# A change to a kernel

A Trainium2 kernel in raw Bass. Each change is traced through the code before it is run; then its result is given, and at the end why.

## The inputs

The reference program's inputs, by name, type and shape:

~~~text
L0_attn_x: float32 [16, 256, 128]
L0_attn_qkv_w: float32 [128, 384]
L0_attn_qkv_b: float32 [384]
L0_attn_out_w: float32 [128, 128]
L0_attn_out_b: float32 [128]
L0_attn_g_attn: float32 [128]
L0_attn_b_attn: float32 [128]
L0_attn_g1: float32 [128]
L0_attn_b1: float32 [128]
L0_attn_g2: float32 [128]
L0_attn_b2: float32 [128]
L0_attn_w_ctx: float32 [128, 128]
L0_attn_w_x: float32 [128, 128]
L0_attn_b_inl: float32 [128]
L0_attn_ff_w1: float32 [128, 512]
L0_attn_ff_b1: float32 [512]
L0_attn_ff_w2: float32 [512, 128]
L0_attn_ff_b2: float32 [128]
L0_ffn_up: float32 [8, 256, 128]
L0_ffn_gate: float32 [8, 256, 128]
L0_ffn_down: float32 [8, 128, 256]
L0_ffn_router: float32 [8, 128]
L0_ffn_w_up_s: float32 [256, 128]
L0_ffn_w_gate_s: float32 [256, 128]
L0_ffn_w_down_s: float32 [128, 256]
L0_c: float32 [16, 128]
L0_wmod: float32 [128, 768]
L1_attn_Wp: float32 [128, 40]
L1_attn_bp: float32 [40]
L1_attn_Wv: float32 [128, 128]
L1_attn_Wo: float32 [128, 128]
L1_ffn_router_w: float32 [128, 8]
L1_ffn_up_w: float32 [7, 128, 512]
L1_ffn_gate_w: float32 [7, 128, 512]
L1_ffn_down_w: float32 [7, 512, 128]
L1_ffn_shared_up_w: float32 [128, 512]
L1_ffn_shared_gate_w: float32 [128, 512]
L1_ffn_shared_down_w: float32 [512, 128]
L1_c: float32 [16, 128]
L1_wmod: float32 [128, 768]
~~~

## The kernel

This version passes the check below. Parts that the changes do not touch are left out, as marked.

~~~python
import concourse.bass as bass
from concourse import mybir
from contextlib import ExitStack
FP32 = mybir.dt.float32
BF16 = mybir.dt.bfloat16
ALU = mybir.AluOpType
ACT = mybir.ActivationFunctionType
AX_X = mybir.AxisListType.X
P = 128
BATCH, SEQ, D = 16, 256, 128
TOK = BATCH * SEQ
CH = 512
NCH = TOK // CH
BPC = CH // SEQ
HEADS0, HD0 = 16, 8
HEADS1, HD1, DEPTH = 8, 16, 5
LEAVES = 2 ** DEPTH
FF = 512
STEPS, DT = 8, 0.1
EPS = 1e-5
E0, HID0 = 8, 256
E1, HID1, R1 = 7, 512, 8
ALPHA = 2.0
TILES = TOK // P
SLOTS = TILES + 7
ROW = D + 2
RING = 6
SQ = P // 32
def adaln_kernel(nc, a):
    ctx = ExitStack()
    with ctx:
        def sb(name, shape, dt=FP32):
            return ctx.enter_context(nc.sbuf_tensor(name, shape, dt))
        def sem(name):
            return ctx.enter_context(nc.semaphore(name))
        X = sb("X", [P, TOK])
        H = sb("H", [P, TILES * ROW])
        N = sb("N", [P, TOK])
        ATT = sb("ATT", [P, TOK])
        XS = sb("XS", [P, TOK])
        V = N
        ident = sb("ident", [P, P])
        identb = sb("identb", [P, P], BF16)
        center = sb("center", [P, P])
        meanm = sb("meanm", [P, P])
        maskqk = sb("maskqk", [P, P], BF16)
        maskkq = sb("maskkq", [P, P], BF16)
        qmask = sb("qmask", [P, 4])
        prefix = sb("prefix", [P, P])
        before = sb("before", [P, P])
        ones = sb("ones", [P, P])
        rank = sb("rank", [P, 8])
        upto = sb("upto", [P, 8, 8])
        tile_starts = sb("tile_starts", [P, 40])
        tile_ids = sb("tile_ids", [P, 40])
        token_ids = sb("token_ids", [P, TILES], mybir.dt.int32)
        wqkv = sb("wqkv", [P, 3 * D])
        wout = sb("wout", [P, D])
        wctx = sb("wctx", [P, D])
        wx = sb("wx", [P, D])
        wxs = sb("wxs", [P, D])
        w1 = sb("w1", [P, FF])
        w2 = sb("w2", [P, FF // P, D])
        cols = sb("cols", [P, 16])
        b1c = sb("b1c", [P, FF // P])
        vb = sb("vb", [P, 2, D])
        cT = sb("cT", [P, 2, BATCH])
# ... lines 68 to 78 left out
        VAW = 2 * HEADS0 * 32 + 32
# ... lines 80 to 95 left out
        vones = sb("vones", [P, 56])
        mx = sb("mx", [P, 2, 4, 4])
        mxr = sb("mxr", [P, 2, 4, 4])
        mxs = sb("mxs", [P, 2, P], BF16)
# ... lines 100 to 109 left out
        def table(x, n):
            return x[:, n * 256:(n + 1) * 256].rearrange("p (t e) -> p t e", e=8)
# ... lines 112 to 122 left out
        sorted_rows = [nc.dram_tensor(f"sorted_rows{l}", (SLOTS * P, ROW), FP32) for l in range(2)]
        token_rows = [nc.dram_tensor(f"token_rows{l}", (TOK + SLOTS * P, D), FP32) for l in range(2)]
        PS = ctx.enter_context(nc.psum_tensor("PS", [P, 8, CH], FP32))
        C_QB, C_KB, C_OUTB, C_GA, C_BA, C_G1, C_B1, C_G2, C_B2, C_INL, C_FB2 = range(11)
        def col(n):
            return cols[:, n:n + 1]
        ld_x, ld_c, ld_a, ld_b, ld_m0, ld_l1, ld_m1 = [sem(f"ld_{n}") for n in ("x", "c", "a", "b", "m0", "l1", "m1")]
        credit = sem("credit")
        mod_silu, mod_ps, mod_step = sem("mod_silu"), sem("mod_ps"), sem("mod_step")
        ln_cen, ln_sq, ln_var, ln_lv, ln_rs, ln_xn, ln_out = [sem("ln_" + n) for n in ("cen", "sq", "var", "lv", "rs", "xn", "out")]
        a_qkps, a_q, a_vps, a_va = [sem("a_" + n) for n in ("qkps", "q", "vps", "va")]
        a_s, a_mx, a_st, a_sp, a_mt, a_m = [sem("a_" + n) for n in ("s", "mx", "st", "sp", "mt", "m")]
# ... lines 135 to 142 left out
        RS = [{n: sem(f"r{l}_{n}") for n in (
# ... lines 144 to 154 left out
        LN_PSC, LN_PSV = 0, 4
        A_PST, A_PSO, A_PSM = 4, 6, 7
        A_UNITS = 8 * BATCH
        A_LAG = 11
        A_STEPS = 8 * (BATCH + 2)
        B_PSO = 6
        LN_EXP = "natural_log_exp_and_others"
        LN_MODA0, LN_ATTN, LN_G1, LN_G2, LN_MODB0, LN_MODA1, LN_MODB1 = range(7)
        LNO = 4
        LD_M0 = 11 * 16
        MOE = [dict(l=0, E=E0, NH=HID0 // P, HID=HID0, up=up0, gate=gate0, down=down0, rw=rw0, cap=E0 - 1, ln=LN_MODB0),
               dict(l=1, E=E1, NH=HID1 // P, HID=HID1, up=up1, gate=gate1, down=down1, rw=rw1, cap=E1 - 1, ln=LN_MODB1)]
        LOADS = [(SLOTS - r + RING - 1) // RING for r in range(RING)]
        @block.sync
        def _(sp):
# ... lines 170 to 175 left out
            for dst, src in ((wqkv, a["wqkv"]), (wout, a["wout"]), (vb, a["vb"]), (qmask, a["qmask"]),
                             (ident, a["ident"]), (identb, a["identb"]), (maskqk, a["maskqk"]),
                             (maskkq, a["maskkq"])):
                sp.dma_start(dst[...], src).then_inc(ld_a, 16)
            for dst, src in ((wctx, a["wctx"]), (wx, a["wx"]), (w1, a["w1"]), (w2, a["w2"]), (b1c, a["b1c"])):
# ... lines 181 to 196 left out
            def tiles(l):
                q = RS[l]
                sp.wait_ge(q["dispatched"], 16 * TILES)
                for k in range(SLOTS):
                    r = k % RING
                    if k >= RING:
                        sp.wait_ge(q["xk"], k - RING + 1)
                        sp.wait_ge(q["y"], k - RING + 1)
                        sp.wait_ge(q["sent"][r], k // RING * 16)
                    sp.dma_start(slot_in[:, r, :], sorted_rows[l][k * P:(k + 1) * P, :]).then_inc(q["load"][r], 16)
            def returned(l):
                q = RS[l]
                sp.wait_ge(q["s_x"], NCH)
                for r in range(RING):
                    sp.wait_ge(q["sent"][r], 16 * LOADS[r])
                for n in range(4):
                    sp.dma_start(N[:, 2 * n * CH:2 * (n + 1) * CH].rearrange("p (n d) -> p n d", d=D),
                                 token_rows[l][2 * n * CH:2 * (n + 1) * CH, :].rearrange("(n p) d -> p n d", p=P)
                                 ).then_inc(r_rows[n], 16)
# ... lines 216 to 225 left out
        def _(pe):
            def ln(call, src, ready=None, between=None):
                def centre(k):
                    if ready:
                        ready(k)
                    pe.wait_ge(ln_xn, 8 * call + k + 1)
                    nc.tensor.matmul(PS[:, LN_PSC + k % 4, :], center[:, :], src[:, k * CH:(k + 1) * CH],
                                     start=True, stop=True).then_inc(ln_cen, 1)
                centre(0)
                centre(1)
                for k in range(NCH):
                    t = 8 * call + k
                    pe.wait_ge(ln_sq, t + 1)
                    pe.wait_ge(ln_lv, t + 1)
                    nc.tensor.matmul(PS[:, LN_PSV + k % 2, :], meanm[:, :], sqb[:, k % 4, :],
                                     start=True, stop=True).then_inc(ln_var, 1)
                    if k + 2 < NCH:
                        centre(k + 2)
                    if between:
                        between(k)
            pe.wait_ge(ld_c, 80)
            pe.wait_ge(mod_silu, 1)
            for l in range(2):
                for m in range(6):
                    c = (l * 6 + m) * BATCH
                    last = nc.tensor.matmul(PS[:, 7, c:c + BATCH], wmod[:, l, m * D:(m + 1) * D], sc[:, l, :],
                                            start=True, stop=True)
            last.then_inc(mod_ps, 1)
            pe.wait_ge(ld_x, 64)
            pe.wait_ge(credit, 2)
            ln(LN_MODA0, X)
            ln(LN_ATTN, H, lambda k: pe.wait_ge(ln_out, LNO + k + 1))
            pe.wait_ge(ln_out, LNO + 16)
            pe.wait_ge(ld_a, 128)
            pe.wait_ge(mod_step, 6)
            mask_qk = maskqk[:, :].rearrange("p (o k) -> p o k", o=1).to_broadcast([P, 2, P])
            mask_kq = maskkq[:, :].rearrange("p (o k) -> p o k", o=1).to_broadcast([P, 2, P])
            def project_qk(b):
                if b == 1:
                    pe.wait_ge(a_q, 1)
                elif b:
                    pe.wait_ge(a_m, b - 1)
                x = N[:, b * SEQ:(b + 1) * SEQ]
                nc.tensor.matmul(PS[:, A_PSM, 0:SEQ], wqkv[:, 0:D], x, start=True, stop=True)
                nc.tensor.matmul(PS[:, A_PSM, SEQ:2 * SEQ], wqkv[:, D:2 * D], x, start=True, stop=True).then_inc(a_qkps, 1)
            def project_v(b):
                if b + 1 < BATCH:
                    pe.wait_ge(a_q, b + 2)
                else:
                    pe.wait_ge(a_m, b)
                for n in range(2):
                    m = nc.tensor.matmul(PS[:, A_PSM, n * D:(n + 1) * D], N[:, b * SEQ + n * P:b * SEQ + (n + 1) * P],
                                         wqkv[:, 2 * D:3 * D], start=True, stop=True)
                m.then_inc(a_vps, 1)
            def transpose_maxima(b):
                pe.wait_ge(a_sp, b + 1)
                pe.wait_ge(a_va, b + 1)
                if b >= 2:
                    pe.wait_ge(a_att, b - 1)
                for n, block in enumerate((0, 1, 1)):
                    m = nc.tensor.matmul(PS[:, A_PSM, n * P:(n + 1) * P], mxs[:, block, :], identb[:, :],
                                         start=True, stop=True)
                m.then_inc(a_mt, 1)
            def out_project(b):
                pe.wait_ge(a_on, b + 1)
                if b + 2 < BATCH:
                    pe.wait_ge(a_va, b + 3)
                elif b == BATCH - 2:
                    pe.wait_ge(a_m, BATCH)
                elif b == BATCH - 1:
                    pe.wait_ge(a_att, b)
                nc.tensor.matmul(PS[:, A_PSM, SEQ:2 * SEQ], wout[:, :], ao[:, :], start=True, stop=True).then_inc(a_pj, 1)
            def row_masks(t):
                if t >= 2:
                    pe.wait_ge(a_mx, t - 1)
                for n in range(2):
                    nc.tensor.matmul(PS[:, 2 * (t % 2) + n, P:3 * P].rearrange("p (o k) -> p o k", o=2), identb[:, :],
                                     mask_qk, start=True, stop=True)
            def row_scores(t, low):
                b, g = t // 8, t % 8 // 2
                for n in range(2):
                    j = 2 * (t % 2) + n
                    r = slice(32 * j, 32 * j + 32)
                    if low:
                        m = nc.tensor.matmul(PS[:, j, SEQ:SEQ + P], qm[r, b % 3, g, 0:P], kf[r, b % 3, 0:P],
                                             start=False, stop=True, skip_group_check=True)
                    else:
                        m = nc.tensor.matmul(PS[:, j, 0:SEQ], qm[r, b % 3, g, P:SEQ], kf[r, b % 3, :],
                                             start=False, stop=True, skip_group_check=True)
                if low:
                    m.then_inc(a_s, 1)
            def minus_maxima(v):
                b, g, pair = v // 8, v % 8 // 2, (2 * (v % 2), 2 * (v % 2) + 1)
                if v % 8 == 0:
                    pe.wait_ge(a_m, b + 1)
                if v:
                    pe.wait_ge(a_p, v)
                for j in pair:
                    r = slice(32 * j, 32 * j + 32)
                    nc.tensor.matmul(PS[:, A_PST + j % 2, 0:3 * P], selb[r, g, :], mrow[r, b % 2, :], start=True, stop=True)
            def key_scores(v, high):
                b, g = v // 8, v % 8 // 2
                for n in range(2):
                    j = 2 * (v % 2) + n
                    r = slice(32 * j, 32 * j + 32)
                    if high:
                        m = nc.tensor.matmul(PS[:, A_PST + n, SEQ:SEQ + P], kf[r, b % 3, P:SEQ], qm[r, b % 3, g, P:SEQ],
                                             start=False, stop=True, skip_group_check=True)
                    else:
                        m = nc.tensor.matmul(PS[:, A_PST + n, 0:SEQ], kf[r, b % 3, 0:P], qm[r, b % 3, g, :],
                                             start=False, stop=True, skip_group_check=True)
                if high:
                    m.then_inc(a_t, 1)
            def sums(w):
                b, g = w // 4, w % 4
                pe.wait_ge(a_cut, 2 * w + 2)
                if g == 0 and b:
                    pe.wait_ge(a_on, b)
                for k in range(2):
                    for j in range(4):
                        m = nc.tensor.matmul(PS[32 * j:32 * j + 32, A_PSO, SEQ + P * k:2 * SEQ],
                                             vones[:, 24 - HD0 * g:56 - HD0 * g], pw[:, w % 2, j, SEQ * k:SEQ + P * k],
                                             start=(g == 0 and k == 0), stop=True, skip_group_check=True,
                                             tile_position=(0, 32 * j))
                m.then_inc(a_sm, 1)
            def weigh(w):
                b, g = w // 4, w % 4
                if g == 0:
                    pe.wait_ge(a_va, b + 1)
                if g == 3:
                    pe.wait_ge(a_ln, b + 1)
                for k in range(2):
                    for j in range(4):
                        o = b % 2 * VAW + (HEADS0 * k + 4 * j + g) * 32 + 24 - HD0 * g
                        m = nc.tensor.matmul(PS[32 * j:32 * j + 32, A_PSO, P * k:SEQ], region[:, o:o + 32],
                                             pw[:, w % 2, j, SEQ * k:SEQ + P * k], start=False, stop=True,
                                             skip_group_check=True, tile_position=(0, 32 * j))
                m.then_inc(a_av, 1)
            project_qk(0)
            for t in range(A_STEPS):
                b, u, v = t // 8, t % 8, t - A_LAG
                rows_on, keys_on = t < A_UNITS, 0 <= v < A_UNITS
                if u == 0 and b < BATCH:
                    pe.wait_ge(a_q, b + 1)
                if rows_on:
                    row_masks(t)
                if keys_on:
                    minus_maxima(v)
                if rows_on:
                    row_scores(t, False)
                if keys_on:
                    key_scores(v, False)
                if rows_on:
                    row_scores(t, True)
                if keys_on:
                    key_scores(v, True)
                if v % 2 == 0 and 0 <= v // 2 - 1 < 4 * BATCH:
                    sums(v // 2 - 1)
                if v % 2 == 1 and 0 <= v // 2 - 1 < 4 * BATCH:
                    weigh(v // 2 - 1)
                if u == 1 and 1 <= b <= BATCH:
                    transpose_maxima(b - 1)
                if u == 3 and b + 1 < BATCH:
                    project_qk(b + 1)
                if u == 6 and b < BATCH:
                    project_v(b)
                if u == 7 and b >= 2:
                    out_project(b - 2)
            pe.wait_ge(a_h, BATCH)
# ... lines 395 to 398 left out
            for q in range(STEPS * NCH):
                half, n, k = q // (4 * STEPS), q // 4 % STEPS, q % 4
                s = slice((4 * half + k) * CH, (4 * half + k + 1) * CH)
                if n == 0:
                    if half:
                        pe.wait_ge(i_u, q - 3)
                    nc.tensor.matmul(PS[:, k, :], wctx[:, :], ATT[:, s], start=True, stop=False)
                    nc.tensor.matmul(PS[:, k, :], wxs[:, :], XS[:, s], start=False, stop=True).then_inc(i_p, 1)
                else:
                    pe.wait_ge(i_v, q - 3)
                    nc.tensor.matmul(PS[:, k, :], wxs[:, :], V[:, s], start=False, stop=True,
                                     skip_group_check=True).then_inc(i_p, 1)
            pe.wait_ge(i_h, NCH)
            ln(LN_G2, H)
# ... lines 413 to 448 left out
                def shared_in(j):
                    x = N[:, j // NH * CH:(j // NH + 1) * CH]
                    h = slice(j % NH * P, (j % NH + 1) * P)
                    pe.wait_ge(q["s_silu"], j + 1)
                    nc.tensor.matmul(PS[:, j % 2, :], gate[:, E, h], x, start=True, stop=True).then_inc(q["s_gate"], 1)
                    pe.wait_ge(q["s_hidden"], j + 1)
                    nc.tensor.matmul(PS[:, 2 + j % 2, :], up[:, E, h], x, start=True, stop=True).then_inc(q["s_up"], 1)
                def shared_out(j):
                    t, hb = j // NH, j % NH
                    pe.wait_ge(q["s_hidden"], j + 3)
                    if hb == 0 and t >= 2:
                        pe.wait_ge(q["s_x"], t - 1)
                    m = nc.tensor.matmul(PS[:, 4 + t % 2, :], down[:, E, hb, :], rsb[:, j % 2, :],
                                         start=(hb == 0), stop=(hb == NH - 1))
                    if hb == NH - 1:
                        m.then_inc(q["s_sum"], 1)
# ... lines 465 to 474 left out
                def first_column(k):
                    return pe.value_load(eid[0:1, k:k + 1], min_val=0, max_val=c["cap"] * HID)
                def turn(k):
                    r = k % RING
                    pe.wait_ge(q["load"][r], (k // RING + 1) * 16)
                    if k:
                        pe.wait_ge(q["xf"], k)
                    nc.tensor.transpose(PS[:, 7, 0:P], slot_in[:, r, 0:D], ident[:, :]).then_inc(q["xk"], 1)
                def gate_up(k, e):
                    b = k % 2
                    pe.wait_ge(q["xf"], k + 1)
                    if k >= 2:
                        pe.wait_ge(q["silu"], k - 1)
                    nc.tensor.matmul(PS[:, b, 0:HID], xnb[:, b, 0:P], gate_f[:, bass.ds(e, HID)],
                                     start=True, stop=True).then_inc(q["gate"], 1)
                    if k >= 2:
                        pe.wait_ge(q["hidden"], k - 1)
                    nc.tensor.matmul(PS[:, 2 + b, 0:HID], xnb[:, b, 0:P], up_f[:, bass.ds(e, HID)],
                                     start=True, stop=True).then_inc(q["up"], 1)
                def turn_hidden(k):
                    b = k % 2
                    pe.wait_ge(q["hidden"], k + 1)
                    if k >= 2:
                        pe.wait_ge(q["hf"], k - 1)
                    for n in range(NH):
                        m = nc.tensor.transpose(PS[:, 4 + b, n * P:(n + 1) * P], rsb[:, b, n * P:(n + 1) * P], ident[:, :])
                    m.then_inc(q["ht"], 1)
                def sum_down(k, e):
                    b = k % 2
                    pe.wait_ge(q["hf"], k + 1)
                    if k:
                        pe.wait_ge(q["y"], k)
                    for n in range(NH):
                        m = nc.tensor.matmul(PS[:, 6, 0:D], rsb[:, 2 + b, n * P:(n + 1) * P],
                                             down_f[:, bass.ds(e + n * D, D)], start=(n == 0), stop=(n == NH - 1))
                    m.then_inc(q["down"], 1)
# ... lines 511 to 526 left out
            def turn_back(l, k):
                q = RS[l]
                pe.wait_ge(r_rows[k // 2], 16 * l + 16)
                if k >= 2:
                    pe.wait_ge(q["x"], k - 1)
                for n in range(4):
                    m = nc.tensor.transpose(PS[:, 6 + k % 2, n * P:(n + 1) * P], N[:, k * CH + n * P:k * CH + (n + 1) * P],
                                            ident[:, :])
                m.then_inc(q["back"], 1)
# ... lines 536 to 538 left out
            def residual_ready(k):
                pe.wait_ge(RS[0]["x"], k + 1)
                if k + 2 < NCH:
                    turn_back(0, k + 2)
# ... lines 543 to 547 left out
            def project_zv(b):
                if b:
                    pe.wait_ge(b_va, b)
                for n in range(2):
                    x = N[:, b * SEQ + n * P:b * SEQ + (n + 1) * P]
                    nc.tensor.matmul(PS[:, 4, n * 40:(n + 1) * 40], x, wp[:, :], start=True, stop=True)
                    last = nc.tensor.matmul(PS[:, 4, (1 + n) * D:(2 + n) * D], x, wv1[:, :], start=True, stop=True)
                last.then_inc(b_zv, 1)
            def transpose_leaves(b):
                pe.wait_ge(b_lv, b + 1)
                if b:
                    pe.wait_ge(b_lw, b)
                for g in range(2):
                    for n in range(2):
                        h = n * HEADS1 + 4 * g
                        last = nc.tensor.transpose(PS[:, 5, g * SEQ + n * P:g * SEQ + (n + 1) * P],
                                                   levels[DEPTH][:, h:h + 4, :].rearrange("p h l -> p (h l)"), ident[:, :])
                last.then_inc(b_lt, 1)
            def prefix_sums(b):
                pe.wait_ge(b_lf, b + 1)
                nc.tensor.matmul(PS[:, 5, :], prefix[:, :], lf[:, b % 2, :, :].rearrange("p g t -> p (g t)"),
                                 start=True, stop=True).then_inc(b_w, 1)
# ... lines 570 to 607 left out
            def out_project1(b):
                pe.wait_ge(b_on, b + 1)
                nc.tensor.matmul(PS[:, B_PSO + b % 2, 0:SEQ], wo1[:, :], ao[:, :], start=True, stop=True).then_inc(b_pj, 1)
# ... lines 611 to 635 left out
        def _(act):
# ... lines 637 to 643 left out
            def ln(call, between=None):
                def square(k):
                    act.wait_ge(ln_cen, 8 * call + k + 1)
                    nc.scalar.activation(sqb[:, k % 4, :], PS[:, LN_PSC + k % 4, :], ACT.Square).then_inc(ln_sq, 1)
                square(0)
                square(1)
                for k in range(NCH):
                    t = 8 * call + k
                    act.wait_ge(ln_var, t + 1)
                    nc.scalar.activation(rsb[:, k % 4, :], PS[:, LN_PSV + k % 2, :], ACT.Ln, bias=EPS).then_inc(ln_lv, 1)
                    if k + 2 < NCH:
                        square(k + 2)
                    act.wait_ge(ln_lv, t + 3)
                    nc.scalar.activation(rsb[:, k % 4, :], rsb[:, k % 4, :], ACT.Exp, scale=-0.5).then_inc(ln_rs, 1)
                    if between:
                        between(k)
# ... lines 660 to 663 left out
            def queries(b):
                act.wait_ge(a_qkps, b + 1)
                if b >= 3:
                    act.wait_ge(a_t, 8 * (b - 2))
            def query(b, g):
                m = nc.scalar.activation(qm[:, b % 3, g, :], PS[:, A_PSM, 0:SEQ], ACT.Identity, bias=qbm[:, g:g + 1],
                                         scale=qmask[:, g:g + 1])
                if g == 3:
                    m.then_inc(a_q, 1)
            def keys(b):
                nc.scalar.activation(kf[:, b % 3, :], PS[:, A_PSM, SEQ:2 * SEQ], ACT.Identity, bias=col(C_KB))
            def copy_maxima(b):
                act.wait_ge(a_mt, b + 1)
                if b >= 2:
                    act.wait_ge(a_t, 8 * (b - 1))
                nc.scalar.activation(mrow[:, b % 2, :], PS[:, A_PSM, 0:3 * P], ACT.Copy).then_inc(a_m, 1)
            def exps(v):
                w, j = v // 2, 2 * (v % 2)
                act.wait_ge(a_t, v + 1)
                if w >= 2:
                    act.wait_ge(a_av, w - 1)
                nc.scalar.activation(pw[:, w % 2, j:j + 2, :], PS[:, A_PST:A_PST + 2, 0:3 * P], ACT.Exp).then_inc(a_p, 1)
            def invert_sums(b):
                act.wait_ge(a_sm, 4 * b + 4)
                if b:
                    act.wait_ge(a_on, b)
                nc.scalar.activation(rec[:, :], PS[:, A_PSO, SEQ:2 * SEQ], ACT.Ln).then_inc(a_ln, 1)
                act.wait_ge(a_ln, b + 1)
                nc.scalar.activation(rec[:, :], rec[:, :], ACT.Exp, scale=-1.0).then_inc(a_rec, 1)
            def add_bias(b):
                act.wait_ge(a_pj, b + 1)
                nc.scalar.activation(ATT[:, b * SEQ:(b + 1) * SEQ], PS[:, A_PSM, SEQ:2 * SEQ], ACT.Identity,
                                     bias=col(C_OUTB)).then_inc(a_att, 1)
            act.wait_ge(mod_step, 6)
            queries(0)
            keys(0)
# ... lines 700 to 737 left out
                def keep_rows(k):
                    act.wait_ge(q["xt"], k + 1)
                    nc.scalar.activation(rows[l][:, 4 * k:4 * k + 4, 0:D], PS[:, 7, :].rearrange("p (n d) -> p n d", d=D),
                                         ACT.Copy).then_inc(q["xt_sb"], 1)
# ... lines 742 to 751 left out
                def copy_x(k):
                    act.wait_ge(q["xk"], k + 1)
                    nc.scalar.activation(xnb[:, k % 2, 0:P], PS[:, 7, 0:P], ACT.Copy).then_inc(q["xf"], 1)
                def silu(k):
                    b = k % 2
                    act.wait_ge(q["gate"], k + 1)
                    if k >= 2:
                        act.wait_ge(q["hidden"], k - 1)
                    nc.scalar.activation(sqb[:, b, 0:HID], PS[:, b, 0:HID], ACT.Silu).then_inc(q["silu"], 1)
                def weight(k):
                    r = k % RING
                    act.wait_ge(q["down"], k + 1)
                    if k >= RING:
                        act.wait_ge(q["sent"][r], k // RING * 16)
                    nc.scalar.activation(slot_out[:, r, :], PS[:, 6, 0:D], ACT.Copy,
                                         scale=slot_in[:, r, D + 1:D + 2]).then_inc(q["y"], 1)
# ... lines 768 to 780 left out
            def exp_z(b):
                act.wait_ge(b_z, b + 1)
                nc.scalar.activation(ez[:, :], zb[:, :], ACT.Exp, scale=-1.0).then_inc(b_ez, 1)
            def copy_sums(b):
                act.wait_ge(b_w, b + 1)
                nc.scalar.activation(lw[:, b % 2, :, :].rearrange("p g t -> p (g t)"), PS[:, 5, :], ACT.Copy).then_inc(b_lw, 1)
            def exps_wave(w):
                for i in range(2):
                    act.wait_ge(b_s, 2 * w + i + 1)
                    nc.scalar.activation(pw[:, w % 2, 2 * i:2 * i + 2, :], PS[:, 2 * i:2 * i + 2, 0:3 * P], ACT.Exp,
                                         scale=1.0 / DEPTH).then_inc(b_p, 1)
            def invert_sums1(b):
                act.wait_ge(b_av, 2 * b + 2)
                for j in range(4):
                    half, c = 64 * (j % 2), SEQ * (j // 2)
                    last = nc.scalar.activation(rec[32 * j:32 * j + 32, :], PS[half + 32:half + 64, B_PSO + b % 2, c:c + SEQ], ACT.Ln)
                last.then_inc(b_ln, 1)
                act.wait_ge(b_ln, b + 1)
                nc.scalar.activation(rec[:, :], rec[:, :], ACT.Exp, scale=-1.0).then_inc(b_rec, 1)
# ... lines 800 to 814 left out
        def _(dve):
# ... lines 816 to 822 left out
            dve.wait_ge(mod_ps, 1)
            nc.vector.tensor_copy(mod[:, :, :, :].rearrange("p l m b -> p (l m b)"), PS[:, 7, 0:12 * BATCH]).then_inc(mod_step, 1)
            dve.wait_ge(mod_step, 1)
            for l in range(2):
                for n, m in ((0, 2), (1, 5)):
                    nc.vector.tensor_scalar(gsg[:, 2 * l + n, :], mod[:, l, m, :], 0.0, 2.0, ALU.is_ge, ALU.mult)
                    nc.vector.scalar_tensor_tensor(out=gab[:, 2 * l + n, :], in0=mod[:, l, m, :], scalar=-1.0,
                                                   in1=mod[:, l, m, :], op0=ALU.mult, op1=ALU.max)
                for m in (1, 4):
                    last = nc.vector.tensor_scalar(mod[:, l, m, :], mod[:, l, m, :], 1.0, None, ALU.add)
            last.then_inc(mod_step, 1)
            dve.wait_ge(mod_step, 2)
            nc.vector.tensor_scalar(gab[:, :, :], gab[:, :, :], 0.25, None, ALU.max)
            nc.vector.tensor_scalar(gsg[:, :, :], gsg[:, :, :], -1.0, None, ALU.add).then_inc(mod_step, 1)
            dve.wait_ge(mod_step, 3)
            nc.vector.tensor_tensor(gab[:, :, :], gsg[:, :, :], gab[:, :, :], ALU.mult).then_inc(mod_step, 1)
            dve.wait_ge(mod_step, 4)
            def ln(call, dst, scale, shift, ahead=None, between=None):
                def settle_chunk(k):
                    dve.wait_ge(ln_xn, 8 * call + k + 5)
                    if scale.shape[1] == 1:
                        m = nc.vector.tensor_scalar(dst[:, k * CH:(k + 1) * CH], xnb[:, k % 4, :], scale, shift,
                                                    ALU.mult, ALU.add)
                    else:
                        for b in range(BPC):
                            n = k * BPC + b
                            m = nc.vector.tensor_scalar(dst[:, n * SEQ:(n + 1) * SEQ], xnb[:, k % 4, b * SEQ:(b + 1) * SEQ],
                                                        scale[:, n:n + 1], shift[:, n:n + 1], ALU.mult, ALU.add)
                    m.then_inc(ln_out, 1)
                for k in range(NCH):
                    t = 8 * call + k
                    if ahead:
                        ahead(k)
                    dve.wait_ge(ln_rs, t + 1)
                    dve.wait_ge(ln_out, t + 1)
                    nc.vector.tensor_tensor(xnb[:, k % 4, :], PS[:, LN_PSC + k % 4, :], rsb[:, k % 4, :],
                                            ALU.mult).then_inc(ln_xn, 1)
                    if k:
                        settle_chunk(k - 1)
                    if between:
                        between(k)
                settle_chunk(NCH - 1)
            ln(LN_MODA0, H, mod[:, 0, 1, :], mod[:, 0, 0, :])
            ln(LN_ATTN, N, col(C_GA), col(C_BA))
            dve.wait_ge(ld_a, 128)
            nc.vector.tensor_scalar(selb[:, :, :], qmask[:, :].rearrange("p (g o) -> p g o", o=1).to_broadcast([P, 4, P]),
                                    0.0, None, ALU.is_gt).then_inc(mod_step, 1)
            nc.vector.tensor_scalar(qbm[:, :], qmask[:, :], col(C_QB), None, ALU.mult).then_inc(mod_step, 1)
            def maxima(t):
                g, j, s = t % 8 // 2, 2 * (t % 2), 2 * (t % 2)
                dve.wait_ge(a_s, t + 1)
                nc.vector.reduce_max(mx[:, 1, j:j + 2, g], PS[:, s:s + 2, 0:SEQ], AX_X, negate=True)
                nc.vector.reduce_max(mx[:, 0, j:j + 2, g], PS[:, s:s + 2, SEQ:SEQ + P], AX_X, negate=True).then_inc(a_mx, 1)
            def split_maxima(b):
                parts = mxs[:, :, :].rearrange("p n (j g s) -> p n j g s", j=4, s=HD0)
                dve.wait_ge(a_mx, 8 * b + 8)
                if b:
                    dve.wait_ge(a_mt, b)
                nc.vector.tensor_copy(parts[:, :, :, :, 0], mx[:, :, :, :]).then_inc(a_st, 1)
                dve.wait_ge(a_st, 3 * b + 1)
                nc.vector.tensor_tensor(mxr[:, :, :, :], mx[:, :, :, :], parts[:, :, :, :, 0], ALU.subtract).then_inc(a_st, 1)
                nc.vector.tensor_tensor(parts[:, :, :, :, 1], mx[:, :, :, :], parts[:, :, :, :, 0],
                                        ALU.subtract).then_inc(a_st, 1)
                dve.wait_ge(a_st, 3 * b + 3)
                nc.vector.tensor_tensor(parts[:, :, :, :, 2], mxr[:, :, :, :], parts[:, :, :, :, 1],
                                        ALU.subtract).then_inc(a_sp, 1)
            def values(b):
                o = b % 2 * VAW
                dve.wait_ge(a_vps, b + 1)
                if b >= 2:
                    dve.wait_ge(a_av, 4 * (b - 1))
                nc.vector.tensor_tensor(region[:, o:o + 2 * HEADS0 * 32].rearrange("p (k c) -> p k c", c=32)[:, :, 24:32],
                                        PS[:, A_PSM, 0:2 * D].rearrange("p (k d) -> p k d", d=HD0),
                                        vb[:, :, :].rearrange("p n (h d) -> p (n h) d", d=HD0), ALU.add).then_inc(a_va, 1)
            def normalise(b):
                dve.wait_ge(a_rec, b + 1)
                dve.wait_ge(a_av, 4 * b + 4)
                if b:
                    dve.wait_ge(a_pj, b)
                nc.vector.tensor_tensor(ao[:, :], PS[:, A_PSO, 0:SEQ], rec[:, :], ALU.mult).then_inc(a_on, 1)
            dve.wait_ge(va_ones, 4)
            for t in range(A_STEPS):
                b, u = t // 8, t % 8
                if t < A_UNITS:
                    maxima(t)
                if u == 4 and b >= 2:
                    normalise(b - 2)
                if u == 6 and b < BATCH:
                    values(b)
                if u == 7 and b < BATCH:
                    split_maxima(b)
            dve.wait_ge(ld_b, 80)
            nc.vector.tensor_scalar(wxs[:, :], wx[:, :], DT * DT, None, ALU.mult).then_inc(i_w, 1)
            nc.vector.tensor_scalar(g1s[:, :], cols[:, C_G1:C_B1 + 1], 1.0 / (DT * DT), None, ALU.mult).then_inc(i_w, 1)
            dve.wait_ge(i_w, 2)
            ln(LN_G1, XS, g1s[:, 0:1], g1s[:, 1:2])
            def step_of(q):
                return q // (4 * STEPS), q // 4 % STEPS, q % 4
            def drive(q):
                half, n, k = step_of(q)
                s = slice((4 * half + k) * CH, (4 * half + k + 1) * CH)
                dve.wait_ge(i_u, q + 1)
                if n:
                    dve.wait_ge(i_x, q - 3)
                m = nc.vector.scalar_tensor_tensor(out=PS[:, 4 + k, :] if n else V[:, s], in0=XS[:, s], scalar=-DT * DT,
                                                   in1=PS[:, 4 + k, :], op0=ALU.mult, op1=ALU.add)
                m.then_inc(i_d if n else i_v, 1)
            def velocity(q):
                half, n, k = step_of(q)
                s = slice((4 * half + k) * CH, (4 * half + k + 1) * CH)
                if n:
                    dve.wait_ge(i_d, half * 4 * (STEPS - 1) + 4 * (n - 1) + k + 1)
                    nc.vector.scalar_tensor_tensor(out=V[:, s], in0=V[:, s], scalar=1.0 - DT, in1=PS[:, 4 + k, :],
                                                   op0=ALU.mult, op1=ALU.add).then_inc(i_v, 1)
            def settle(c):
                s = slice(c * CH, (c + 1) * CH)
                dve.wait_ge(i_x, c // 4 * 4 * STEPS + 4 * (STEPS - 1) + c % 4 + 1)
                nc.vector.scalar_tensor_tensor(out=H[:, s], in0=XS[:, s], scalar=DT * DT, in1=H[:, s],
                                               op0=ALU.mult, op1=ALU.add).then_inc(i_h, 1)
            for q in range(STEPS * NCH):
                if q == 4 * STEPS:
# ... lines 944 to 954 left out
            with dve.Fori(0, NCH // 2) as i:
                for k in range(2):
                    t = i * 2 + k
                    dve.wait_ge(f_y, t + 2)
                    nc.vector.scalar_tensor_tensor(out=H[:, bass.ds(t * CH, CH)], in0=PS[:, 4 + k, :], scalar=col(C_FB2),
                                                   in1=H[:, bass.ds(t * CH, CH)], op0=ALU.add, op1=ALU.add).then_inc(f_hy, 1)
                    dve.wait_ge(f_hy, t + 3)
                    for b in range(BPC):
# ... lines 963 to 967 left out
            def gated(l, n, ps):
                return nc.vector.scalar_tensor_tensor(out=X[:, n * SEQ:(n + 1) * SEQ], in0=ps,
                                                      scalar=gab[:, 2 * l + 1, n:n + 1], in1=X[:, n * SEQ:(n + 1) * SEQ],
                                                      op0=ALU.mult, op1=ALU.add)
            def moe(c):
                E, NH, HID, l, q = c["E"], c["NH"], c["HID"], c["l"], RS[c["l"]]
                def keep_rows(k):
                    dve.wait_ge(q["xt"], k + 1)
                    nc.vector.tensor_copy(rows[l][:, 4 * k:4 * k + 4, 0:D],
                                          PS[:, 7, :].rearrange("p (n d) -> p n d", d=D)).then_inc(q["xt_sb"], 1)
# ... lines 978 to 985 left out
                def shared_next(n):
                    for j in range(todo[0], min(todo[0] + n, NCH * NH)):
                        dve.wait_ge(q["s_silu"], j + 3)
                        dve.wait_ge(q["s_up"], j + 1)
                        nc.vector.tensor_tensor(rsb[:, j % 2, :], sqb[:, j % 2, :], PS[:, 2 + j % 2, :],
                                                ALU.mult).then_inc(q["s_hidden"], 1)
                        if j and j % NH == 0:
                            add_shared(j // NH - 1)
                    todo[0] += n
                def add_shared(t):
                    dve.wait_ge(q["s_sum"], t + 1)
                    for b in range(BPC):
                        m = gated(l, t * BPC + b, PS[:, 4 + t % 2, b * SEQ:(b + 1) * SEQ])
                    m.then_inc(q["s_x"], 1)
                done = [0]
                def link(ins):
                    done[0] += 1
                    ins.then_inc(q["step"], 1)
                    dve.wait_ge(q["step"], done[0])
                def over(x, shape):
                    return x.to_broadcast(shape)
                def last_axis(x):
                    return x.rearrange("p (n o) -> p n o", o=1)
# ... lines 1009 to 1064 left out
                nc.vector.tensor_scalar(eid[:, :], small[:, 0, :], float(c["cap"]), float(HID), ALU.min,
                                        ALU.mult).then_inc(q["pos"], 1)
                shared_next(NCH * NH - todo[0])
                add_shared(NCH - 1)
                def gate_hidden(k):
                    b = k % 2
                    dve.wait_ge(q["silu"], k + 1)
                    dve.wait_ge(q["up"], k + 1)
                    if k >= 2:
                        dve.wait_ge(q["ht"], k - 1)
                    nc.vector.tensor_tensor(rsb[:, b, 0:HID], sqb[:, b, 0:HID], PS[:, 2 + b, 0:HID],
                                            ALU.mult).then_inc(q["hidden"], 1)
                def copy_hidden(k):
                    b = k % 2
                    dve.wait_ge(q["ht"], k + 1)
                    if k >= 2:
                        dve.wait_ge(q["down"], k - 1)
                    nc.vector.tensor_copy(rsb[:, 2 + b, 0:HID], PS[:, 4 + b, 0:HID]).then_inc(q["hf"], 1)
# ... lines 1083 to 1087 left out
            def add_routed(l, k):
                dve.wait_ge(RS[l]["back"], k + 1)
                for b in range(BPC):
                    m = gated(l, k * BPC + b, PS[:, 6 + k % 2, b * SEQ:(b + 1) * SEQ])
                m.then_inc(RS[l]["x"], 1)
# ... lines 1093 to 1098 left out
            def values1(b):
                dve.wait_ge(b_zv, b + 1)
                nc.vector.tensor_tensor(zb[:, :], PS[:, 4, 0:80], bp[:, :, :].rearrange("p n z -> p (n z)"), ALU.add).then_inc(b_z, 1)
                for g in range(2):
                    last = nc.vector.tensor_copy(
                        va1[:, b % 4, :, g::2, HD1 * g:HD1 * (g + 1)],
                        PS[:, 4, D:3 * D].rearrange("p (n h d) -> p n h d", n=2, d=HD1)[:, :, g::2, :])
                last.then_inc(b_va, 1)
            def leaves(b):
                dve.wait_ge(b_ez, b + 1)
                L = b * 6
                nc.vector.tensor_scalar(ez[:, :], ez[:, :], 1.0, None, ALU.add).then_inc(b_st, 1)
                dve.wait_ge(b_st, L + 1)
                e = ez[:, :].rearrange("p (h d o) -> p h d o", d=DEPTH, o=1)
                nc.vector.reciprocal(pq[:, :, :, 0:1], e).then_inc(b_st, 1)
                dve.wait_ge(b_st, L + 2)
                nc.vector.tensor_scalar(pq[:, :, :, 1:2], pq[:, :, :, 0:1], -1.0, 1.0, ALU.mult, ALU.add).then_inc(b_st, 1)
                for d in range(2, DEPTH + 1):
                    dve.wait_ge(b_st, L + d + 1)
# ... lines 1118 to 1124 left out
            def copy_leaves(b):
                dve.wait_ge(b_lt, b + 1)
                nc.vector.tensor_copy(lf[:, b % 2, :, :].rearrange("p g t -> p (g t)"), PS[:, 5, :]).then_inc(b_lf, 1)
            def normalise1(b):
                dve.wait_ge(b_rec, b + 1)
                for j in range(4):
                    half, c = 64 * (j % 2), SEQ * (j // 2)
                    last = nc.vector.tensor_tensor(ao[32 * j:32 * j + 32, :], PS[half:half + 32, B_PSO + b % 2, c:c + SEQ],
                                                   rec[32 * j:32 * j + 32, :], ALU.mult)
                last.then_inc(b_on, 1)
            def residual1(b):
                dve.wait_ge(b_pj, b + 1)
                s = slice(b * SEQ, (b + 1) * SEQ)
                nc.vector.scalar_tensor_tensor(out=X[:, s], in0=PS[:, B_PSO + b % 2, 0:SEQ], scalar=gab[:, 2, b:b + 1],
                                               in1=X[:, s], op0=ALU.mult, op1=ALU.add).then_inc(b_x, 1)
            dve.wait_ge(va_ones, 7)
            values1(0)
# ... lines 1142 to 1162 left out
        def _(pool):
            def cut(v):
                w, j = v // 2, 2 * (v % 2)
                pool.wait_ge(a_p, v + 1)
                x = pw[:, w % 2, j:j + 2, :]
                for k in range(2):
                    m = nc.gpsimd.affine_select(x[:, :, SEQ * k:SEQ * k + P], x[:, :, SEQ * k:SEQ * k + P], [[0, 2], [1, P]],
                                                ALU.is_ge, 0.0, base=0, channel_multiplier=-1)
                m.then_inc(a_cut, 1)
            def residual(b):
                pool.wait_ge(a_att, b + 1)
                s = slice(b * SEQ, (b + 1) * SEQ)
                nc.gpsimd.tensor_tensor(H[:, s], H[:, s], ATT[:, s], ALU.add).then_inc(a_h, 1)
            def clear_values(x, count, width):
                nc.gpsimd.memset(x, 0.0).then_inc(va_ones, 1)
                for g in range(32 // width):
                    pool.wait_ge(va_ones, count + 1)
                    nc.gpsimd.memset(x[:, :, :, g::32 // width, 32 + width * g:32 + width * (g + 1)], 1.0).then_inc(va_ones, 1)
# ... lines 1181 to 1185 left out
            for v in range(A_UNITS):
                cut(v)
                if v % 8 == 6 and v > 16:
                    residual(v // 8 - 2)
            residual(BATCH - 2)
            residual(BATCH - 1)
            for q in range(STEPS * NCH):
                c = 4 * (q // (4 * STEPS)) + q % 4
                s = slice(c * CH, (c + 1) * CH)
                pool.wait_ge(i_v, q + 1)
                nc.gpsimd.tensor_tensor(XS[:, s], XS[:, s], V[:, s], ALU.add).then_inc(i_x, 1)
            def moe(c):
                l, q = c["l"], RS[c["l"]]
# ... lines 1199 to 1203 left out
                def send(k):
                    r = k % RING
                    pool.wait_ge(q["y"], k + 1)
                    nc.gpsimd.indirect_dma_start(
                        token_rows[l][:, :], bass.IndirectOffsetOnAxis(slot_in[:, r, D:D + 1].bitcast(mybir.dt.int32), 0),
                        slot_out[:, r, :], None).then_inc(q["sent"][r], 16)
# ... lines 1210 to 1215 left out
def kernel(**inputs):
    import numpy as np
    import ml_dtypes
    import concourse.bacc as _bacc
    from concourse.bass_utils import run_bass_kernel_spmd as _run
    g = {k: np.asarray(v) for k, v in inputs.items()}
    f = np.float32
    nc = _bacc.Bacc("TRN2", target_bir_lowering=False, num_devices=1)
    arr = {}
    arr["xT"] = g["L0_attn_x"].reshape(TOK, D).T
    arr["cT"] = np.stack([g["L0_c"].T, g["L1_c"].T], 1)
    arr["wmod"] = np.stack([g["L0_wmod"], g["L1_wmod"]], 1)
    names = ["L0_attn_out_b", "L0_attn_g_attn", "L0_attn_b_attn", "L0_attn_g1", "L0_attn_b1", "L0_attn_g2",
             "L0_attn_b2", "L0_attn_b_inl", "L0_attn_ff_b2"]
    qb = g["L0_attn_qkv_b"].reshape(3, D)
    arr["cols"] = np.stack([qb[0], qb[1]] + [g[n] for n in names] + [np.zeros(D, f)] * 5, 1)
    arr["center"] = (np.eye(D) - 1.0 / D).astype(f)
    arr["meanm"] = np.full((D, D), 1.0 / D, f)
    arr["ident"] = np.eye(P, dtype=f)
    arr["identb"] = np.eye(P).astype(ml_dtypes.bfloat16)
    q, k = np.arange(P)[:, None], np.arange(P)[None, :]
    arr["maskqk"] = np.where(k > q, -1e30, 0.0).astype(ml_dtypes.bfloat16)
    arr["maskkq"] = np.where(k < q, -1e30, 0.0).astype(ml_dtypes.bfloat16)
    arr["qmask"] = np.where((np.arange(P)[:, None] % 32) // HD0 == np.arange(4)[None, :], HD0 ** -0.5, 0.0).astype(f)
    arr["vb"] = np.broadcast_to(qb[2], (P, 2, D))
    arr["wqkv"] = g["L0_attn_qkv_w"]
    arr["wout"] = g["L0_attn_out_w"]
    arr["wctx"] = g["L0_attn_w_ctx"]
    arr["wx"] = g["L0_attn_w_x"]
    arr["w1"] = g["L0_attn_ff_w1"]
    arr["w2"] = g["L0_attn_ff_w2"].reshape(FF // P, P, D).transpose(1, 0, 2)
    arr["b1c"] = g["L0_attn_ff_b1"].reshape(FF // P, P).T
    up = np.concatenate([g["L0_ffn_up"], g["L0_ffn_w_up_s"][None]], 0)
    gate = np.concatenate([g["L0_ffn_gate"], g["L0_ffn_w_gate_s"][None]], 0)
    down = np.concatenate([g["L0_ffn_down"], g["L0_ffn_w_down_s"][None]], 0)
    arr["up0"] = up.transpose(2, 0, 1)
    arr["gate0"] = gate.transpose(2, 0, 1)
    arr["down0"] = down.reshape(E0 + 1, D, HID0 // P, P).transpose(3, 0, 2, 1)
    arr["rw0"] = g["L0_ffn_router"].T
    up = np.concatenate([g["L1_ffn_up_w"], g["L1_ffn_shared_up_w"][None]], 0)
    gate = np.concatenate([g["L1_ffn_gate_w"], g["L1_ffn_shared_gate_w"][None]], 0)
    down = np.concatenate([g["L1_ffn_down_w"], g["L1_ffn_shared_down_w"][None]], 0)
    arr["up1"] = up.transpose(1, 0, 2)
    arr["gate1"] = gate.transpose(1, 0, 2)
# ... lines 1260 to 1265 left out
    x = np.arange(LEAVES)[:, None] ^ np.arange(LEAVES)[None, :]
    arr["prefix"] = np.kron(np.eye(SQ), np.sum([x < 2 ** n for n in range(DEPTH)], 0)).astype(f)
    arr["rank"] = np.broadcast_to(8.0 - np.arange(8), (P, 8)).astype(f)
    arr["before"] = np.triu(np.ones((P, P), f), 1)
    arr["ones"] = np.ones((P, P), f)
    arr["upto"] = np.broadcast_to(np.tril(np.ones((8, 8), f)), (P, 8, 8))
    arr["tile_starts"] = np.broadcast_to(np.arange(40) * P, (P, 40)).astype(f)
    arr["tile_ids"] = np.broadcast_to(np.arange(40), (P, 40)).astype(f)
    arr["token_ids"] = (np.arange(TILES)[None, :] * P + np.arange(P)[:, None]).astype(np.int32)
    empty = np.zeros((SLOTS * P, ROW), f)
    empty.view(np.int32)[:, D] = TOK + np.arange(SLOTS * P)
    arr["empty_rows"] = empty
    arrays, args = {}, {}
    for n, v in arr.items():
        v = np.ascontiguousarray(v)
        arrays[n + "_dram"] = v
        args[n] = nc.dram_tensor(n + "_dram", v.shape, mybir.dt.from_np(v.dtype), kind="ExternalInput").ap()
    args["out"] = nc.dram_tensor("out_dram", (D, TOK), FP32, kind="ExternalOutput").ap()
# ... lines 1284 to 1287 left out
~~~

## The check

Each version is built for the chip and then run in the instruction-level simulator with its race detector on. The run must end, and the outputs must be finite and agree with the reference within bounds. A version can fail by a data race, a semaphore race, a deadlock, NaN or inf, wrong values, a read of memory that it has not written, or a refusal by the build. The simulator fills memory that was never written with NaN and refuses most reads of bytes that still belong to an earlier tile. The race detector takes semaphore waits and drains, with what follows from them, as order. Queue order serves between TensorE's matmuls and transposes, except in the row-tile case below; on another engine it does not order a compute instruction's write after an earlier compute instruction's read, whatever the distance. It also counts as data races, when nothing orders them, two engines on one PSUM bank and 32-partition quadrant, reads included; two matmuls from different row tiles of one tiling mode into one bank and quadrant; and two Pool instructions in which different Q7 cores both read or both write the same 16 partitions, the cores being counted from each operand's start partition. A wait on an engine's compute instruction covers its earlier compute instructions. Most reads of SBUF or PSUM bytes last written under another tensor's name are refused, padding included.

## Change 1, to the kernel above

~~~diff
--- before.py
+++ after.py
@@ -43,7 +43,7 @@
         identb = sb("identb", [P, P], BF16)
         center = sb("center", [P, P])
         meanm = sb("meanm", [P, P])
-        maskqk = sb("maskqk", [P, P], BF16)
+        maskqk = sb("maskqk", [P, SEQ])
         maskkq = sb("maskkq", [P, P], BF16)
         qmask = sb("qmask", [P, 4])
         prefix = sb("prefix", [P, P])
@@ -258,8 +258,6 @@
             pe.wait_ge(ln_out, LNO + 16)
             pe.wait_ge(ld_a, 128)
             pe.wait_ge(mod_step, 6)
-            mask_qk = maskqk[:, :].rearrange("p (o k) -> p o k", o=1).to_broadcast([P, 2, P])
-            mask_kq = maskkq[:, :].rearrange("p (o k) -> p o k", o=1).to_broadcast([P, 2, P])
             def project_qk(b):
                 if b == 1:
                     pe.wait_ge(a_q, 1)
@@ -295,23 +293,19 @@
                 elif b == BATCH - 1:
                     pe.wait_ge(a_att, b)
                 nc.tensor.matmul(PS[:, A_PSM, SEQ:2 * SEQ], wout[:, :], ao[:, :], start=True, stop=True).then_inc(a_pj, 1)
-            def row_masks(t):
-                if t >= 2:
-                    pe.wait_ge(a_mx, t - 1)
-                for n in range(2):
-                    nc.tensor.matmul(PS[:, 2 * (t % 2) + n, P:3 * P].rearrange("p (o k) -> p o k", o=2), identb[:, :],
-                                     mask_qk, start=True, stop=True)
             def row_scores(t, low):
                 b, g = t // 8, t % 8 // 2
+                if t >= 2 and not low:
+                    pe.wait_ge(a_mx, t - 1)
                 for n in range(2):
                     j = 2 * (t % 2) + n
                     r = slice(32 * j, 32 * j + 32)
                     if low:
                         m = nc.tensor.matmul(PS[:, j, SEQ:SEQ + P], qm[r, b % 3, g, 0:P], kf[r, b % 3, 0:P],
-                                             start=False, stop=True, skip_group_check=True)
+                                             start=True, stop=True)
                     else:
                         m = nc.tensor.matmul(PS[:, j, 0:SEQ], qm[r, b % 3, g, P:SEQ], kf[r, b % 3, :],
-                                             start=False, stop=True, skip_group_check=True)
+                                             start=True, stop=True)
                 if low:
                     m.then_inc(a_s, 1)
             def minus_maxima(v):
@@ -367,8 +361,6 @@
                 rows_on, keys_on = t < A_UNITS, 0 <= v < A_UNITS
                 if u == 0 and b < BATCH:
                     pe.wait_ge(a_q, b + 1)
-                if rows_on:
-                    row_masks(t)
                 if keys_on:
                     minus_maxima(v)
                 if rows_on:
@@ -866,13 +858,17 @@
             ln(LN_ATTN, N, col(C_GA), col(C_BA))
             dve.wait_ge(ld_a, 128)
             nc.vector.tensor_scalar(selb[:, :, :], qmask[:, :].rearrange("p (g o) -> p g o", o=1).to_broadcast([P, 4, P]),
-                                    0.0, None, ALU.is_gt).then_inc(mod_step, 1)
+                                    0.0, -1.0, ALU.is_gt, ALU.mult).then_inc(mod_step, 1)
             nc.vector.tensor_scalar(qbm[:, :], qmask[:, :], col(C_QB), None, ALU.mult).then_inc(mod_step, 1)
             def maxima(t):
-                g, j, s = t % 8 // 2, 2 * (t % 2), 2 * (t % 2)
+                g = t % 8 // 2
                 dve.wait_ge(a_s, t + 1)
-                nc.vector.reduce_max(mx[:, 1, j:j + 2, g], PS[:, s:s + 2, 0:SEQ], AX_X, negate=True)
-                nc.vector.reduce_max(mx[:, 0, j:j + 2, g], PS[:, s:s + 2, SEQ:SEQ + P], AX_X, negate=True).then_inc(a_mx, 1)
+                for j in (2 * (t % 2), 2 * (t % 2) + 1):
+                    nc.vector.tensor_tensor_reduce(PS[:, j, 0:SEQ], PS[:, j, 0:SEQ], maskqk[:, :], 1.0, -3e38, ALU.add, ALU.max,
+                                                   mx[:, 1, j, g:g + 1])
+                    m = nc.vector.tensor_tensor_reduce(PS[:, j, SEQ:SEQ + P], PS[:, j, SEQ:SEQ + P], maskqk[:, P:SEQ], 1.0, -3e38,
+                                                       ALU.add, ALU.max, mx[:, 0, j, g:g + 1])
+                m.then_inc(a_mx, 1)
             def split_maxima(b):
                 parts = mxs[:, :, :].rearrange("p n (j g s) -> p n j g s", j=4, s=HD0)
                 dve.wait_ge(a_mx, 8 * b + 8)
@@ -1234,7 +1230,7 @@
     arr["ident"] = np.eye(P, dtype=f)
     arr["identb"] = np.eye(P).astype(ml_dtypes.bfloat16)
     q, k = np.arange(P)[:, None], np.arange(P)[None, :]
-    arr["maskqk"] = np.where(k > q, -1e30, 0.0).astype(ml_dtypes.bfloat16)
+    arr["maskqk"] = np.concatenate([np.zeros((P, P), f), np.where(k > q, -1e30, 0.0).astype(f)], 1)
     arr["maskkq"] = np.where(k < q, -1e30, 0.0).astype(ml_dtypes.bfloat16)
     arr["qmask"] = np.where((np.arange(P)[:, None] % 32) // HD0 == np.arange(4)[None, :], HD0 ** -0.5, 0.0).astype(f)
     arr["vb"] = np.broadcast_to(qb[2], (P, 2, D))
~~~

### Trace

**Step 1. Hunks in order.**
- `maskqk` goes from [P, P] BF16 to [P, SEQ] FP32: 256 to 1024 bytes per partition.
- The PE views `mask_qk` and `mask_kq` are removed.
- `row_masks` is removed. Its wait on `a_mx` moves into `row_scores` (high part only), and both score matmuls in banks 0-3 become `start=True`.
- The call `row_masks(t)` leaves the loop.
- `selb` becomes (qmask > 0) * -1. `maxima` uses four `tensor_tensor_reduce` instructions per step, in place in banks 0-3, reading `maskqk` and writing `mx`.
- The host array `maskqk` becomes [zeros, triangle] in float32.

**Step 2. Is the new `maskqk` loaded in full, in its dtype, before DVE reads it?** The sync engine runs `sp.dma_start(dst[...], src).then_inc(ld_a, 16)` over eight pairs, so the full count is 8 * 16 = 128. The host array is a concatenation of two [128, 128] float32 blocks, giving [128, 256], equal to the tile, so there is no cast on the SP queue. DVE has `dve.wait_ge(ld_a, 128)` before `selb`, ahead of every `maxima`. That line closes the first-read question. Growth is 768 bytes per partition. The total cannot be formed from the printed allocations.

**Step 3. Does the mask meet the right columns?** The high matmul has queries P:SEQ as output partitions and keys 0:SEQ as columns. All of keys 0:127 are allowed, and keys 128:255 need k > q blocked. The array is zeros, then `np.where(k > q, -1e30, 0.0)`. The low matmul has queries 0:P and keys 0:P in columns 256:384, and takes `maskqk[:, P:SEQ]`, the triangle. The removed matmul put two triangles at columns 128:384, which are the same places. The values agree.

**Step 4. Do two `start=True` matmuls in one bank lose anything?** At t = 0, n = 0, the high part writes bank 0 columns 0:256, and later the low part writes bank 0 columns 256:384. The Trainium skill's PSUM page says a first matmul clears bits over the whole bank and quadrants but leaves data alone. The high result is already complete, nothing later accumulates onto it, and the low part only overwrites its own columns. At t = 2 both columns are overwritten again. No value depends on a cleared bit, and no stale mask remains: column range 0:384 is rewritten each time.

**Step 5. Do different row tiles now meet in one bank?** With j = 2 * (t % 2) + n, even t gives rows 0:32 into bank 0 and rows 32:64 into bank 1. Odd t gives rows 64:96 into bank 2 and rows 96:128 into bank 3. Bank j is always written by row tile j. Thus each rewrite is by the same tile. Banks 4 and 5 are shared by j and j + 2, but `pe.wait_ge(a_p, v)` in `minus_maxima` remains: at v = 1 it waits for the exponentials of v = 0, which waited for `a_t`.

**Step 6. Is PE ordered after the new DVE writes of PSUM?** DVE at t does `dve.wait_ge(a_s, t + 1)`. PE increments `a_s` on the last low matmul of step t, and that covers the earlier ones. At t = 2 PE waits `a_mx` >= 1, so `maxima(0)` has finished all four instructions in banks 0 and 1. At t = 64 it waits for 63, the completion of `maxima(62)`, same parity. At t = 127 it waits for 126, completion of `maxima(125)`, banks 2 and 3. The increment sits on the fourth instruction, and a wait on it covers the other three. DVE writing in banks 0 and 1 while PE writes banks 2 and 3 is not a bank conflict.

**Step 7. Did the earlier position of the wait protect `minus_maxima`?** It now comes before the `a_mx` wait. At t = 11, v = 0, it reads `mrow` and `selb` and writes banks 4 and 5. `pe.wait_ge(a_m, b + 1)` is 1: ACT's `copy_maxima(0)` follows `a_mt`, which follows `a_sp`, which follows the `selb` write in DVE's queue. For v > 0 `a_p` orders the bank reads. Its own waits suffice.

**Step 8. What of the first and last use of banks 0-3?** Before t = 0 PE has waited `ln_out` >= LNO + 16, which follows the last DVE products and, through `ln_rs` and `ln_lv`, ACT's earlier squares. After the loop `pe.wait_ge(a_h, BATCH)` follows Pool's residuals, hence `a_att`, the last `a_m`, `a_sp`, and `a_mx` = 128. The next layer norm cannot overtake `maxima(127)`.

**Step 9. Is the new DVE instruction legal?** `in0` and `out` are FP32 in PSUM and `in1` is SBUF, so only one tensor input is in PSUM, as the skill's PSUM page requires. The output is 4 bytes wide. Shapes are [P, 256] with [P, 256], and [P, 128] with [P, 128]; the accumulator output is [P, 1]. Output equals `in0` element by element. The skill does not say how this builder's argument list reads; the order out, inputs, scale 1.0, seed -3e38, add, max, accumulator is self-consistent. The seed lies below -1e30 and is finite in FP32. The diagonal always leaves one real score in each row.

**Step 10. Is there a same-engine hazard on `mx`?** `split_maxima(b)` waits `a_mx` >= 8b + 8 before reading. Its three readers of `mx` are closed by `dve.wait_ge(a_st, 3 * b + 3)`: at b = 0 that is 3, at b = 15 it is 48. `maxima(8b + 8)` writes after that wait. The fourth instruction reads only `mxr` and `parts`. Within a step the four `mx` addresses differ: blocks 1 and 0, two values of j.

**Step 11. Does the sign survive?** Formerly `negate=True` gave -max, and `selb` 1 selected it. Now `mx` holds +max, the three-part split keeps that sign, and `selb` is -1 or 0. The product added to the key scores is again -max. Negating the selector or the parts gives the same products. The `mod_step` total stays 6.

**Step 12. Are there leftover users of removed names?** No printed line uses `mask_kq` or `mask_qk` after the change. `score_wave` is partly left out, and whether it names `mask_kq` cannot be read. No fault is taken from it.

**Step 13. Weighing.** No printed path gives a race, stale read, wrong sign or wrong mask column. The riskiest new access is the DVE write back into banks 0-3, closed by `pe.wait_ge(a_mx, t - 1)` before the next score matmul of the same parity. The residual risk lies in the builder's treatment of the new instruction and in the unseen `score_wave`. The forecast is that the version passes.

Verdict before the run: it passes the check (chance of passing: 80 in 100).

### Result

The version passed the check.

## Why change 1 passed

A near version failed with a data race:

~~~text
RaceCondition: Single-core race (core 0)
WRITE(cut_s) without proper synchronization with prior op WRITE(cut_s) which is DVE instruction #59, but this WRITE is only synchronized with DVE instructions through #58.
Prior Instruction I-11719 : DVE TENSOR_TENSOR_REDUCE_ADD_MAX wait:S[a_s]>=1 out=[dt.float32@cut_s_set:[[256, 128], [1, 256]], dt.float32@mx_set+16:[[32, 128], [1, 1]]] in=[dt.float32@PS_set:[[4096, 128], [1, 256]], dt.float32@maskqk_set:[[256, 128], [1, 256]], -300000000000000000000000000000000000000, 1] isa_opcode=174 verify=True op_name=TENSOR_TENSOR_REDUCE_ADD_MAX rd1_en=True subdim=0 shape=CustomDveShape.TTSS imm2=0.0 row=1 perf_max=0 stateful=False 
[cut]
~~~

From that version to this one:

~~~diff
--- before.py
+++ after.py
@@ -45,5 +45,4 @@
         meanm = sb("meanm", [P, P])
         maskqk = sb("maskqk", [P, SEQ])
-        cut_s = sb("cut_s", [P, SEQ])
         maskkq = sb("maskkq", [P, P], BF16)
         qmask = sb("qmask", [P, 4])
@@ -866,7 +865,7 @@
                 dve.wait_ge(a_s, t + 1)
                 for j in (2 * (t % 2), 2 * (t % 2) + 1):
-                    nc.vector.tensor_tensor_reduce(cut_s[:, :], PS[:, j, 0:SEQ], maskqk[:, :], 1.0, -3e38, ALU.add, ALU.max,
+                    nc.vector.tensor_tensor_reduce(PS[:, j, 0:SEQ], PS[:, j, 0:SEQ], maskqk[:, :], 1.0, -3e38, ALU.add, ALU.max,
                                                    mx[:, 1, j, g:g + 1])
-                    m = nc.vector.tensor_tensor_reduce(cut_s[:, 0:P], PS[:, j, SEQ:SEQ + P], maskqk[:, P:SEQ], 1.0, -3e38,
+                    m = nc.vector.tensor_tensor_reduce(PS[:, j, SEQ:SEQ + P], PS[:, j, SEQ:SEQ + P], maskqk[:, P:SEQ], 1.0, -3e38,
                                                        ALU.add, ALU.max, mx[:, 0, j, g:g + 1])
                 m.then_inc(a_mx, 1)
~~~

The change could most easily have broken on the elementwise output that each `tensor_tensor_reduce` must write. In `maxima`, the four instructions of a step have no wait between them. Here their outputs are disjoint: `PS[:, j, 0:SEQ]` and `PS[:, j, SEQ:SEQ + P]`, for two banks j. `mx` also gets four different columns.

The same PSUM bytes return at t + 2, through semaphores. PE does `pe.wait_ge(a_mx, t - 1)` before it rewrites the banks, and DVE then does `dve.wait_ge(a_s, t + 1)`. Each instruction's input and output are the same range, so it needs no shared scratch.

The near version sent every output to `cut_s`. Its message names DVE #59, with `wait:S[a_s]>=1`, a 256-wide `cut_s` output and `mx_set+16`. This is the first reduction of t = 0, j = 0. The later write is cut from the message. It is likely the next instruction, which writes `cut_s[:, 0:P]`, "only synchronized with DVE instructions through #58". The message supplies the deciding rule: two overlapping DVE writes need synchronization, and queue order does not serve.

`cut_s` has no printed reader, and the skill's PSUM page calls VectorE's queue strict FIFO. Harm on a chip is therefore unlikely (not run).

The trace in hindsight. The forecast was right. Step 6 decided most of it: it closed reuse of the banks across steps with `a_mx` and `a_s`. Step 10 checked that the four `mx` addresses differ, but no step asked the same of the elementwise outputs, which is exactly where the near version failed. Step 9 said only "Output equals `in0` element by element". No step about the hardware or the ordering is false; Step 12 misdescribes the listing. Step 9 guessed the builder's argument order; the pass settles it, and the message agrees, listing the scratch and `mx` as outputs. Step 12 calls `score_wave` partly left out, but no printed line names it at all; the pass shows that no removed name broke the build. Step 2 could not form the space total; the pass shows that it fits.

To carry over. When a reduction is replaced by a fused instruction that also writes an elementwise output, check that output like any other write. Back-to-back DVE instructions without a wait need disjoint ranges wherever one of them writes, and each reuse of such a range needs a semaphore path or an explicit drain.
